# A change to a kernel

A Trainium2 kernel in Tile. Each change is traced through the code before it is run; then its result is given, and at the end why.

## The inputs

From the reference program:

~~~python
kernel_name = 'mk_seq_postln_d1_jaxref_r4_7acbf6'
~~~

The reference program's inputs, by name, type and shape:

~~~text
L0_attn_x: float32 [8, 1024, 256]
L0_attn_norm_w: float32 [256]
L0_attn_W_in: float32 [1024, 256]
L0_attn_conv_w: float32 [512, 1, 4]
L0_attn_conv_b: float32 [512]
L0_attn_W_dt: float32 [512, 512]
L0_attn_b_dt: float32 [512]
L0_attn_W_B: float32 [16, 512]
L0_attn_W_C: float32 [16, 512]
L0_attn_A_log: float32 [512, 16]
L0_attn_D_param: float32 [512]
L0_attn_W_out: float32 [256, 512]
L0_attn_residual_scale: float32 []
L0_ffn_w_router: float32 [256, 8]
L0_ffn_w1: float32 [8, 256, 1024]
L0_ffn_b1: float32 [8, 1024]
L0_ffn_w2: float32 [8, 1024, 256]
L0_ffn_b2: float32 [8, 256]
~~~

## The kernel

This version passes the check below. Parts that the changes do not touch are left out, as marked.

~~~python
from contextlib import ExitStack
import concourse.bass as bass
import concourse.tile as tile
from concourse import mybir
from concourse.masks import make_identity
from concourse._compat import with_exitstack
F32 = mybir.dt.float32
I32 = mybir.dt.int32
AF = mybir.ActivationFunctionType
ALU = mybir.AluOpType
AX = mybir.AxisListType
PSUM = bass.MemoryType.PSUM
DRAM = bass.MemoryType.DRAM
P = 128
NB = 4
NC = 4
NS = 16
CN = NC * NS
CH = 10
KCONV = 4
SL = CH + 1
TW = 20
TM = TW + 1
NE = 8
CAPACITY = int(1.5 * 4 * 512 * 2 / NE)
S_CW, S_CB, S_BDT, S_D, S_NW, S_AL, S_RS = 0, 16, 20, 24, 28, 30, 94
S_ALL = 95
@with_exitstack
def mamba_then_moe(ctx, tc, x, w_in, w_dt, w_bc, w_out, small, w_r, w1, b1, w2, b2, out, capacity=CAPACITY):
    nc = tc.nc
    B, L, DM = x.shape
    KM = DM // P
    G = B // NB
    NTOK = B * L
    NT = NTOK // P
    HF = w1.shape[2]
    NH = HF // P
    NSLOT = NE * capacity
    dram = ctx.enter_context(tc.tile_pool(name="dram", bufs=1, space=DRAM))
    x1_d = dram.tile([NTOK, DM], F32, tag="x1_d", name="x1_d")
    lg_d = dram.tile([NTOK, NE], F32, tag="lg_d", name="lg_d")
    ein_d = dram.tile([NSLOT, DM], F32, tag="ein_d", name="ein_d")
    eo_d = dram.tile([NSLOT, DM], F32, tag="eo_d", name="eo_d")
    const = ctx.enter_context(tc.tile_pool(name="const", bufs=1))
    ident = const.tile([P, P], F32, tag="ident", name="ident")
    make_identity(nc, ident)
    ones = const.tile([P, P], F32, tag="ones", name="ones")
    nc.gpsimd.memset(ones, 1.0)
    tri = const.tile([P, P], F32, tag="tri", name="tri")
# ... lines 50 to 54 left out
    desc = const.tile([P, NE], F32, tag="desc", name="desc")
    for e in range(NE):
        nc.gpsimd.memset(desc[:, e : e + 1], float(NE - e))
    eps_ln = const.tile([P, 1], F32, tag="eps_ln", name="eps_ln")
    nc.gpsimd.memset(eps_ln, 1e-5)
    gates = const.tile([P, 2, NT], F32, tag="gates", name="gates")
    slot_g = const.tile([P, 2, NT], I32, tag="slot_g", name="slot_g")
    carry = const.tile([P, NE], F32, tag="carry", name="carry")
    nc.gpsimd.memset(carry, 0.0)
    ps_mm = ctx.enter_context(tc.tile_pool(name="ps_mm", bufs=2, space=PSUM))
    def routing(g, route, rows):
        N = NT // 2
        t0 = g * N
        lg = route.tile([P, N, NE], F32, tag="lg", name=f"lg_{g}")
# ... lines 69 to 71 left out
        def wide(v):
            return v.unsqueeze(2).to_broadcast([P, N, NE])
        descb = desc.unsqueeze(1).to_broadcast([P, N, NE])
        def small_tile(tag):
            return route.tile([P, N], F32, tag=tag, name=f"{tag}_{g}")
        def big_tile(tag):
            return route.tile([P, N, NE], F32, tag=tag, name=f"{tag}_{g}")
# ... lines 79 to 105 left out
        flat = both.rearrange("p i e -> p (i e)")
        within = ps_mm.tile([P, 512], F32, tag="mm", name=f"within_{g}")
        total = ps_mm.tile([P, 512], F32, tag="mm", name=f"total_{g}")
        nc.tensor.matmul(within[:, : N * NE], tri, flat, start=True, stop=True)
        nc.tensor.matmul(total[:, : N * NE], ones, flat, start=True, stop=True)
        tot = route.tile([P, NE, N], F32, tag="tot", name=f"tot_{g}")
# ... lines 112 to 115 left out
        keep_on = route.tile([P, NE, N], F32, tag="keep_on", name=f"keep_on_{g}")
        nc.vector.memset(keep_on, 1.0)
        nc.vector.memset(keep_on[:, :, 0:1], 0.0)
        incl = route.tile([P, NE, N], F32, tag="incl", name=f"incl_{g}")
# ... lines 120 to 137 left out
        slot_s = route.tile([P, 2, N], I32, tag="slot_s", name=f"slot_s_{g}")
# ... lines 139 to 157 left out
        for i in range(N):
            row = rows.tile([P, DM], F32, tag="row", name=f"row_{g}_{i}")
# ... lines 160 to 169 left out
    with ExitStack() as mctx:
        wpool = mctx.enter_context(tc.tile_pool(name="wpool", bufs=1))
        big = mctx.enter_context(tc.tile_pool(name="big", bufs=1))
        pU = mctx.enter_context(tc.tile_pool(name="pU", bufs=4))
        p1 = mctx.enter_context(tc.tile_pool(name="p1", bufs=1))
        p2 = mctx.enter_context(tc.tile_pool(name="p2", bufs=2))
        dbc = mctx.enter_context(tc.tile_pool(name="dbc", bufs=3, space=DRAM))
        ps_u = mctx.enter_context(tc.tile_pool(name="ps_u", bufs=1, space=PSUM))
        ps_b = mctx.enter_context(tc.tile_pool(name="ps_b", bufs=1, space=PSUM))
        ps_y = mctx.enter_context(tc.tile_pool(name="ps_y", bufs=1, space=PSUM))
        ps_n = mctx.enter_context(tc.tile_pool(name="ps_n", bufs=1, space=PSUM))
        zero = p2.tile([P, DM], F32, tag="v", name="zero")
# ... lines 182 to 190 left out
        sm = wpool.tile([P, S_ALL], F32, tag="sm", name="sm")
        nc.sync.dma_start(out=sm, in_=small)
        w_in_sb = wpool.tile([P, KM, 2 * NC * P], F32, tag="w_in", name="w_in_sb")
        nc.sync.dma_start(out=w_in_sb, in_=w_in.rearrange("(k p) o -> p k o", p=P))
        w_dt_sb = wpool.tile([P, NC, NC * P], F32, tag="w_dt", name="w_dt_sb")
        nc.sync.dma_start(out=w_dt_sb, in_=w_dt.rearrange("(k p) o -> p k o", p=P))
        w_bc_sb = wpool.tile([P, NC, 48], F32, tag="w_bc", name="w_bc_sb")
        nc.sync.dma_start(out=w_bc_sb, in_=w_bc.rearrange("(k p) o -> p k o", p=P))
        w_out_sb = wpool.tile([P, NC, DM], F32, tag="w_out", name="w_out_sb")
        nc.sync.dma_start(out=w_out_sb, in_=w_out.rearrange("(k p) o -> p k o", p=P))
        w_r_sb = wpool.tile([P, KM, NE], F32, tag="w_r", name="w_r_sb")
        nc.sync.dma_start(out=w_r_sb, in_=w_r.rearrange("(k p) o -> p k o", p=P))
        brow = wpool.tile([P, P], F32, tag="brow", name="brow")
# ... lines 204 to 207 left out
        hd = wpool.tile([P, NC], F32, tag="hd", name="hd")
        def column(value, tag):
            t = wpool.tile([P, 1], F32, tag=tag, name=tag)
            nc.gpsimd.memset(t, value)
            return t
# ... lines 213 to 217 left out
        mhalf = wpool.tile([P, NB], F32, tag="mhalf", name="mhalf")
        nc.gpsimd.memset(mhalf, -0.5)
        bound = wpool.tile([P, P], F32, tag="bound", name="bound")
        nc.gpsimd.memset(bound, 1.0 / 400.0)
        a16 = wpool.tile([P, CN], F32, tag="a16", name="a16")
        nc.scalar.activation(a16, sm[:, S_AL : S_AL + CN], AF.Tanh, scale=0.5 / (5.0 + 1e-8))
        nc.scalar.activation(a16, a16, AF.Exp, scale=10.0)
        nc.vector.tensor_scalar(a16, a16, -0.5 / (8.0 + 1e-8), None, ALU.mult)
        scl = wpool.tile([P, 1], F32, tag="scl", name="scl")
# ... lines 227 to 235 left out
        taps = wpool.tile([P, NC * KCONV, P], F32, tag="taps", name="taps")
        for i in range(NC * KCONV):
            nc.vector.tensor_scalar(taps[:, i, :], ident, sm[:, S_CW + i : S_CW + i + 1], None, ALU.mult)
        NDA = 8
        dAs = []
        for i in range(NDA):
            d = big.tile([P, NS * NB, SL], F32, tag=f"dA{i}", name=f"dA{i}")
# ... lines 243 to 245 left out
        for i in range(2):
            t = wpool.tile([48, TW // CH, G, NB, SL], F32, tag=f"cst{i}", name=f"cst{i}")
            nc.vector.memset(t, 1.0)
            cst.append(t)
        windows = [(tb, min(TM, L - tb), min(TW, L - tb)) for tb in range(0, L, TW)]
        NW = len(windows)
        QW = TW // CH * G * NC
        todo = []
        def at(time, what, *args):
            todo.append((time, len(todo), what, args))
        def view(t, n, T):
            return t[:, : n * B * T].rearrange("p (c t b) -> p c t b", c=n, b=B)
        W = [dict() for _ in windows]
        units = {}
        def mm(name):
            return ps_mm.tile([P, 512], F32, tag="mm", name=name)
        hist = (KCONV - 1) * B
        def tiles_of(w):
            S = B * windows[w][1]
            return [(lo, min(P, S - lo)) for lo in range(0, S, P)]
        def load(w):
            tb, T, ny = windows[w]
            W[w]["xt"] = []
            for lo, R in tiles_of(w):
                xt = p2.tile([P, DM], F32, tag="xt", name=f"xt_{w}_{lo}", bufs=3)
                nc.sync.dma_start(
                    out=xt[:R],
                    in_=x[:, tb + lo // B : tb + (lo + R) // B, :].rearrange("b t d -> t b d"),
                )
                W[w]["xt"].append(xt)
        def rms(w, step):
            r = W[w]
            if step == 0:
                r["xn"], r["ss"] = [], []
            for i, (lo, R) in enumerate(tiles_of(w)):
                if step == 0:
                    xn = p2.tile([P, DM], F32, tag="xn", name=f"xn_{w}_{lo}", bufs=2)
                    ss = p2.tile([P, 1], F32, tag="ss", name=f"ss_{w}_{lo}")
                    nc.scalar.activation(xn[:R], r["xt"][i][:R], AF.Square, accum_out=ss[:R])
                    r["xn"].append(xn)
                    r["ss"].append(ss)
                ss, xn = r["ss"][i], r["xn"][i]
                if step == 1:
                    nc.gpsimd.tensor_scalar(ss[:R], ss[:R], 1.0 / DM, 1e-6, ALU.mult, ALU.add)
                    nc.gpsimd.tensor_tensor(ss[:R], ss[:R], mhalf[:R, 0:1], ALU.pow)
                if step == 2:
                    nc.vector.tensor_scalar(xn[:R], r["xt"][i][:R], ss[:R], None, ALU.mult)
        def turn(w):
            r = W[w]
            S = B * windows[w][1]
            r["ptr"] = ptr = mm(f"ptr_{w}")
            for i, (lo, R) in enumerate(tiles_of(w)):
                for k in range(KM):
                    nc.tensor.transpose(
                        ptr[:, k * S + lo : k * S + lo + R],
                        r["xn"][i][:R, k * P : (k + 1) * P], ident[:R, :R],
                    )
        def turned(w):
            r = W[w]
            S = B * windows[w][1]
            r["xnT"] = xnT = p2.tile([P, KM * B * TM], F32, tag="xnT", name=f"xnT_{w}")
            for k in range(KM):
                nc.scalar.activation(
                    xnT[:, k * S : (k + 1) * S], r["ptr"][:, k * S : (k + 1) * S], AF.Copy,
                    scale=sm[:, S_NW + k : S_NW + k + 1],
                )
        def project(w, half):
            r = W[w]
            S = B * windows[w][1]
            r["pp", half] = pp = mm(f"pp_{w}_{half}")
            for i in range(2):
                o = 2 * half + i
# ... lines 318 to 324 left out
        def branch(w, half):
            r = W[w]
            S = B * windows[w][1]
            if half == 0:
                r["xb"] = xb = p1.tile([P, NC, hist + TM * B], F32, tag="xb", name=f"xb_{w}")
                if w == 0:
                    nc.gpsimd.memset(xb[:, :, 0:hist], 0.0)
                else:
                    nc.gpsimd.tensor_copy(xb[:, :, 0:hist], W[w - 1]["xh"])
            nc.scalar.copy(
                r["xb"][:, 2 * half : 2 * half + 2, hist : hist + S],
                r["pp", half][:, : 2 * S].rearrange("p (c x) -> p c x", c=2),
            )
            if half == 1 and w + 1 < NW:
                r["xh"] = p2.tile([P, NC, hist], F32, tag="xh", name=f"xh_{w}")
                nc.gpsimd.tensor_copy(r["xh"], r["xb"][:, :, TW * B : TW * B + hist])
        def gate(w, half):
            r = W[w]
            S = B * windows[w][1]
            if half == 0:
                r["sg"] = p2.tile([P, NC * B * TM], F32, tag="sg", name=f"sg_{w}")
            cut = r["sg"][:, half * 2 * S : (half + 1) * 2 * S]
            pp = r["pp", 2 + half]
            nc.scalar.activation(cut, pp[:, : 2 * S], AF.Tanh, scale=0.5)
            nc.vector.scalar_tensor_tensor(cut, cut, 1.0, pp[:, : 2 * S], ALU.add, ALU.mult)
        def convolve(w, c):
            r = W[w]
            S = B * windows[w][1]
            if c % 2 == 0:
                r["pc"] = mm(f"pc_{w}_{c}")
            out_c = r["pc"][:, c % 2 * S : (c % 2 + 1) * S]
            for k in range(KCONV):
                nc.tensor.matmul(
                    out_c, taps[:, c * KCONV + k, :], r["xb"][:, c, k * B : k * B + S],
                    start=(k == 0), stop=False,
                )
            nc.tensor.matmul(
                out_c, brow, ident[:, c : c + 1].to_broadcast([P, S]), start=False, stop=True
            )
        def convolved(w, half):
            r = W[w]
            S = B * windows[w][1]
            if half == 0:
                r["xc"] = p1.tile([P, NC * B * TM], F32, tag="xc", name=f"xc_{w}")
            cut = r["xc"][:, half * 2 * S : (half + 1) * 2 * S]
            nc.scalar.activation(cut, r["pc"][:, : 2 * S], AF.Tanh, scale=0.5)
            nc.vector.scalar_tensor_tensor(
                cut, cut, 1.0, r["pc"][:, : 2 * S], ALU.add, ALU.mult
            )
        def find_bc(w):
            r = W[w]
            S = B * windows[w][1]
            r["pb"] = pb = mm(f"pb_{w}")
            for k in range(NC):
                nc.tensor.matmul(
                    pb[:48, :S], w_bc_sb[:, k, :], r["xc"][:, k * S : (k + 1) * S],
                    start=(k == 0), stop=(k == NC - 1),
                )
        def spread_bc(w):
            tb, T, ny = windows[w]
            r = W[w]
            S = B * T
            nch = (ny + CH - 1) // CH
            pbv = r["pb"][:48, :S].rearrange("p (t g b) -> p g b t", g=G, b=NB)
            cs = cst[w % 2]
            r["b_d"] = dbc.tile([TW // CH, G, NS, NB, CH], F32, tag="b_d", name=f"b_d_{w}")
            r["c_d"] = dbc.tile([TW // CH, G, NS, NB, SL], F32, tag="c_d", name=f"c_d_{w}")
# ... lines 392 to 407 left out
            if w == 0:
                b0 = p1.tile([NS, B], F32, tag="b0", name="b0")
                nc.scalar.copy(b0, r["pb"][:NS, :B])
                b0_d = dbc.tile([NS, B], F32, tag="b0_d", name="b0_d")
                nc.sync.dma_start(out=b0_d, in_=b0)
                r["b0"] = p1.tile([P, NS, B], F32, tag="b0b", name="b0b")
# ... lines 414 to 417 left out
        def skip_of(w, c):
            r = W[w]
            S = B * windows[w][1]
            if c == 0:
                r["dx"] = p2.tile([P, NC * B * TM], F32, tag="dx", name=f"dx_{w}")
            nc.gpsimd.tensor_scalar(
                r["dx"][:, c * S : (c + 1) * S], r["xc"][:, c * S : (c + 1) * S],
                hd[:, c : c + 1], None, ALU.mult,
            )
        def find_dt(w, c):
            r = W[w]
            S = B * windows[w][1]
            if c % 2 == 0:
                r["pd"] = mm(f"pd_{w}_{c}")
            for k in range(NC):
                nc.tensor.matmul(
                    r["pd"][:, c % 2 * S : (c % 2 + 1) * S],
                    w_dt_sb[:, k, c * P : (c + 1) * P],
                    r["xc"][:, k * S : (k + 1) * S],
                    start=(k == 0), stop=(k == NC - 1),
                )
        def clip_dt(w, half):
            r = W[w]
            S = B * windows[w][1]
            if half == 0:
                r["sp"] = p1.tile([P, NC * B * TM], F32, tag="sp", name=f"sp_{w}")
            for i in range(2):
                c = 2 * half + i
                nc.vector.tensor_scalar(
                    r["sp"][:, c * S : (c + 1) * S], r["pd"][:, i * S : (i + 1) * S],
                    sm[:, S_BDT + c : S_BDT + c + 1], 30.0, ALU.add, ALU.min,
                )
        def softplus(w):
            sp = W[w]["sp"][:, : NC * B * windows[w][1]]
            nc.scalar.activation(sp, sp, AF.Exp)
            nc.scalar.activation(sp, sp, AF.Ln, bias=b_one)
            r = W[w]
            T = windows[w][1]
            r["dt"] = p1.tile([P, NC * B * TM], F32, tag="dt", name=f"dt_{w}")
            nc.scalar.activation(
                by_sequence(r["dt"], T), view(sp, NC, T).rearrange("p c t b -> p c b t"), AF.Tanh,
                scale=k_dt, bias=b_tanh,
            )
        def by_sequence(t, T):
            return t[:, : NC * B * T].rearrange("p (c b t) -> p c b t", c=NC, b=B)
        def finish_dt(w):
            dt = W[w]["dt"][:, : NC * B * windows[w][1]]
            nc.vector.tensor_scalar(dt, dt, 2.0 * r_dt, c_dt, ALU.mult, ALU.add)
        def weigh_x(w):
            r = W[w]
            T = windows[w][1]
            r["dtx"] = p2.tile([P, NC * B * TM], F32, tag="dtx", name=f"dtx_{w}")
            for c in range(NC):
                nc.gpsimd.tensor_tensor(
                    by_sequence(r["dtx"], T)[:, c],
                    by_sequence(r["dt"], T)[:, c],
                    view(r["xc"], NC, T)[:, c].rearrange("p t b -> p b t"),
                    ALU.mult,
                )
        NTH = 5
        n_th = 0
        def tanhs(w, c, n0, n1):
# ... lines 480 to 483 left out
            if n0 == 0:
                r["th", c] = big.tile(
# ... lines 486 to 497 left out
        def first_states():
            r = W[0]
            dtxv = by_sequence(r["dtx"], windows[0][1])
            for g in range(G):
                v = units[g, -1]
                v.U = pU.tile([P, CN, NB, SL], F32, tag="U", name=f"U_{g}_first")
                v.h_last = v.U[:, :, :, CH]
                seqs = slice(g * NB, (g + 1) * NB)
                for c in range(NC):
                    nc.gpsimd.tensor_tensor(
                        v.h_last[:, c * NS : (c + 1) * NS, :],
                        dtxv[:, c, seqs, 0].unsqueeze(1).to_broadcast([P, NS, NB]),
                        r["b0"][:, :, seqs],
                        ALU.mult,
                    )
                v.nm = f"{g}_first"
                for step in range(4):
                    norm(v, step)
        def norm(v, step):
            if step == 0:
                v.sq = p2.tile([P, NB, CN], F32, tag="sq", name=f"sq_{v.nm}", bufs=1)
                nc.gpsimd.tensor_tensor(
                    v.sq.rearrange("p b x -> p x b"), v.h_last, v.h_last, ALU.mult
                )
            elif step == 1:
                v.part = p2.tile([P, NB], F32, tag="part", name=f"part_{v.nm}")
                nc.vector.tensor_reduce(v.part, v.sq, AX.X, ALU.add)
            elif step == 2:
                v.total = mm(f"total_{v.nm}")
                nc.tensor.matmul(v.total[:, :NB], bound, v.part, start=True, stop=True)
            elif step == 3:
                v.f = p2.tile([P, NB], F32, tag="f", name=f"f_{v.nm}")
                nc.vector.tensor_scalar(v.f, v.total[:, :NB], 1e-18, None, ALU.add)
                nc.gpsimd.tensor_tensor(v.f, v.f, mhalf, ALU.pow)
            else:
                v.pn = ps_n.tile([P, NB], F32, tag="pn", name=f"pn_{v.nm}")
                nc.tensor.matmul(v.pn, ident, v.f, start=True, stop=True)
        n_dA = 0
        def expand(v, c):
            nonlocal n_dA
            dA = dAs[n_dA % NDA]
            n_dA += 1
            v.dA[c] = dA
            w, g, su = v.w, v.g, v.su
            if su < CH:
                nc.gpsimd.memset(dA[:, :, 1 + su :], 0.0)
            n = min(TW, windows[w][1] - 1)
            th = W[w]["th", c][:, :, : B * n].rearrange("p n (b t) -> p n b t", b=B)
            nc.scalar.activation(
                dA.rearrange("p (n b) t -> p n b t", b=NB)[:, :, :, 1 : 1 + su],
                th[:, :, g * NB : (g + 1) * NB, v.t0 : v.t0 + su], AF.Exp, scale=16.0,
            )
        def need_b(v):
            v.bb = p2.tile([P, NS * NB * CH], F32, tag="bb", name=f"bb_{v.nm}")
            nc.sync.dma_start(
                out=v.bb,
                in_=W[v.w]["b_d"][v.j, v.g].rearrange("n b t -> (n b t)").partition_broadcast(P),
            )
        def place_b(v):
            pb = ps_b.tile([P, 1024], F32, tag="pbc", name=f"pbc_{v.nm}")
            lo = 512 - NS * NB * CH // 2
            v.pb = pb[:, lo : lo + NS * NB * CH]
            nc.scalar.copy(v.pb, v.bb)
        def scan(v, c):
            if c == 0:
                v.U = pU.tile([P, CN, NB, SL], F32, tag="U", name=f"U_{v.nm}")
                v.h_last = v.U[:, :, :, CH]
            ut = ps_u.tile([P, 1024], F32, tag="u", name=f"u_{v.nm}_{c}")
# ... lines 566 to 590 left out
        def need_c(v):
            v.cb = p2.tile([P, NS * NB * SL], F32, tag="cb", name=f"cb_{v.nm}")
            nc.sync.dma_start(
                out=v.cb,
                in_=W[v.w]["c_d"][v.j, v.g].rearrange("n b t -> (n b t)").partition_broadcast(P),
            )
        def times_c(v, c):
            cut = v.U[:, c * NS : (c + 1) * NS].rearrange("p x b t -> p (x b t)")
            nc.gpsimd.tensor_tensor(cut, cut, v.cb, ALU.mult)
        def sum_rest(v, n0, n1):
            ty = v.ty
            if n0 == 0:
                py = ps_y.tile([P, 512], F32, tag="py", name=f"py_{v.nm}")
                v.py = py[:, : NC * NB * ty].rearrange("p (c b t) -> p c b t", c=NC, b=NB)
            Uc = v.U.rearrange("p (c n) b t -> p c n b t", n=NS)
            for n in range(n0, n1):
                nc.tensor.matmul(
                    v.py, ident, Uc[:, :, n, :, 0:ty], start=(n == 0), stop=False
                )
        def sum_last(v):
            ty = v.ty
            r = W[v.w]
            dxv = view(r["dx"], NC, windows[v.w][1]).rearrange("p c t b -> p c b t")
            dxv = dxv[:, :, v.g * NB : (v.g + 1) * NB, v.t0 : v.t0 + ty]
            nc.tensor.matmul(v.py, ident, dxv, start=False, stop=True)
        def gated(v):
            sgv = view(W[v.w]["sg"], NC, windows[v.w][1])
            sgv = sgv[:, :, v.t0 : v.t0 + v.ty, v.g * NB : (v.g + 1) * NB]
            nc.vector.tensor_tensor(sgv, sgv, v.py.rearrange("p c b t -> p c t b"), ALU.mult)
        def load_again(w, lo, R):
            tb = windows[w][0]
            v = p2.tile([P, DM], F32, tag="v", name=f"v_{w}_{lo}", bufs=2)
            nc.sync.dma_start(
                out=v[:R],
                in_=x[:, tb + lo // B : tb + (lo + R) // B, :].rearrange("b t d -> t b d"),
            )
            W[w]["v", lo] = v
        def leave(w, lo, R, step):
            tb, T, ny = windows[w]
            S = B * T
            r = W[w]
            nm = f"{w}_{lo}"
            v = r["v", lo]
            if step == 0:
                r["po", lo] = po = mm(f"po_{nm}")
                for c in range(NC):
                    nc.tensor.matmul(
                        po[:R, :DM], r["sg"][:, c * S + lo : c * S + lo + R], w_out_sb[:, c, :],
                        start=(c == 0), stop=(c == NC - 1),
                    )
            elif step == 1:
                nc.vector.scalar_tensor_tensor(
                    v[:R], r["po", lo][:R, :DM], scl[:R], v[:R], ALU.mult, ALU.add
                )
                st = p2.tile([P, 6], F32, tag="st", name=f"st_{nm}")
                nc.vector.bn_stats(st[:R], v[:R])
                r["mv", lo] = mv = p2.tile([P, 2], F32, tag="mv", name=f"mv_{nm}")
                nc.vector.bn_aggr(mv[:R], st[:R])
            elif step == 2:
                r["rs", lo] = rs = p2.tile([P, 1], F32, tag="rs", name=f"rs_{nm}")
                nc.gpsimd.tensor_scalar(rs[:R], r["mv", lo][:R, 1:2], 0.25e-5, None, ALU.add)
                nc.gpsimd.tensor_tensor(rs[:R], rs[:R], mhalf[:R, 0:1], ALU.pow)
            elif step == 3:
                nc.vector.tensor_scalar(
                    v[:R], v[:R], r["mv", lo][:R, 0:1], r["rs", lo][:R], ALU.subtract, ALU.mult
                )
                a, b = tb + lo // B, tb + (lo + R) // B
                nc.sync.dma_start(out=x1_d.rearrange("(b t) d -> t b d", b=B)[a:b], in_=v[:R])
            elif step == 4:
                r["pt", lo] = pt = mm(f"pt_{nm}")
                for k in range(KM):
                    nc.tensor.transpose(
                        pt[:, k * R : (k + 1) * R], v[:R, k * P : (k + 1) * P], ident[:R, :R]
                    )
            elif step == 5:
                r["vT", lo] = vT = p2.tile([P, KM * P], F32, tag="vT", name=f"vT_{nm}", bufs=1)
                nc.scalar.copy(vT[:, : KM * R], r["pt", lo][:, : KM * R])
            elif step == 6:
                r["pl", lo] = pl = mm(f"pl_{nm}")
                for k in range(KM):
                    nc.tensor.matmul(
                        pl[:R, :NE], r["vT", lo][:, k * R : (k + 1) * R], w_r_sb[:, k, :],
                        start=(k == 0), stop=(k == KM - 1),
                    )
            else:
                lgt = p2.tile([P, NE], F32, tag="lgt", name=f"lgt_{nm}")
                nc.scalar.copy(lgt[:R], r["pl", lo][:R, :NE])
                a, b = tb + lo // B, tb + (lo + R) // B
                nc.sync.dma_start(out=lg_d.rearrange("(b t) e -> t b e", b=B)[a:b], in_=lgt[:R])
        for w, (tb, T, ny) in enumerate(windows):
            t = w * QW
            nch = (ny + CH - 1) // CH
            at(t - 40, load, w)
            for i, d in enumerate((-31.7, -30.9, -28.6)):
                at(t + d, rms, w, i)
            at(t - 27.4, turn, w)
            at(t - 26.5, turned, w)
            at(t - 26.2, project, w, 0)
            at(t - 25.4, branch, w, 0)
            at(t - 25.2, project, w, 1)
            at(t - 24.4, branch, w, 1)
            for c, d in enumerate((-23.2, -22.2, -21.2, -20.2)):
                at(t + d, convolve, w, c)
            at(t - 21.4, convolved, w, 0)
            at(t - 19.4, convolved, w, 1)
            at(t - 19.2, find_bc, w)
            at(t - 18.4, spread_bc, w)
            for c, d in enumerate((-18.2, -17.2, -16.2, -15.2)):
                at(t + d, find_dt, w, c)
            at(t - 16.4, clip_dt, w, 0)
            at(t - 14.4, clip_dt, w, 1)
            for c in range(NC):
                at(t - 8.5 + 0.9 * c, skip_of, w, c)
# ... lines 704 to 710 left out
            for c in range(NC):
                for i in range(0, NS, 2):
                    at(t + starts[c] + (ends[c] - starts[c]) * i / NS, tanhs, w, c, i, i + 2)
            at(t + 1.2, project, w, 2)
            at(t + 2.0, gate, w, 0)
            at(t + 3.2, project, w, 3)
            at(t + 4.0, gate, w, 1)
            for i, (lo, R) in enumerate(
                (lo, min(P, B * ny - lo)) for lo in range(0, B * ny, P)
            ):
                at(t + 18, load_again, w, lo, R)
                for step, d in enumerate((24.4, 25.2, 25.6, 26.5, 27.2, 27.6, 28.4, 28.8)):
                    at(t + d + 1.2 * i, leave, w, lo, R, step)
            for j in range(nch):
                for g in range(G):
                    v = Unit()
                    v.w, v.j, v.g, v.nm = w, j, g, f"{g}_{w}_{j}"
                    v.t0 = j * CH
                    v.ty, v.su = min(CH, ny - v.t0), min(CH, T - 1 - v.t0)
                    v.dA = {}
                    last = tb + v.t0 + v.ty == L
                    n = w * (TW // CH) + j
                    units[g, n] = v
                    q = t + NC * (G * j + g)
                    def start(v=v, n=n):
                        v.before = units[v.g, n - 1]
                    at(q - 5.0, need_b, v)
                    at(q - 0.35, place_b, v)
# ... lines 739 to 744 left out
                    if not last:
                        for step, d in enumerate((4.1, 4.7, 4.9, 5.6, 7.3)):
                            at(q + d, norm, v, step)
                    for i in range(4):
                        at(q + 8.3 + i, sum_rest, v, i * NS // 4, (i + 1) * NS // 4)
                    at(q + 11.4, sum_last, v)
                    at(q + 11.7, gated, v)
        with tc.manual_schedule():
            for g in range(G):
                units[g, -1] = Unit()
                at(NC * g - 0.7, norm, units[g, -1], 4)
            todo.sort(key=lambda e: (e[0], e[1]))
            for _, _, what, args in todo:
                what(*args)
    with ExitStack() as rctx:
        route = rctx.enter_context(tc.tile_pool(name="route", bufs=2))
        rows = rctx.enter_context(tc.tile_pool(name="rows", bufs=4))
        for g in range(2):
            routing(g, route, rows)
    blk = next(n for n in (512, 384, 256, 128) if capacity % n == 0)
    NSB = blk // P
    with ExitStack() as ectx:
        wp = ectx.enter_context(tc.tile_pool(name="ew", bufs=2))
        hp = ectx.enter_context(tc.tile_pool(name="eh", bufs=2))
        ps_e = ectx.enter_context(tc.tile_pool(name="ps_e", bufs=4, space=PSUM))
        b1s = hp.tile([P, NE * NH], F32, tag="b1s", name="b1s", bufs=1)
        nc.sync.dma_start(out=b1s, in_=b1)
        for e in range(NE):
            w1s = wp.tile([P, KM, HF], F32, tag="w1s", name=f"w1s_{e}")
            nc.sync.dma_start(out=w1s, in_=w1[e].rearrange("(k p) h -> p k h", p=P))
            w2s = wp.tile([P, NH, DM], F32, tag="w2s", name=f"w2s_{e}")
            nc.scalar.dma_start(out=w2s, in_=w2[e].rearrange("(k p) o -> p k o", p=P))
            b2s = wp.tile([P, DM], F32, tag="b2s", name=f"b2s_{e}")
            nc.sync.dma_start(out=b2s, in_=b2[e].partition_broadcast(P))
            for t in range(capacity // blk):
                nm = f"{e}_{t}"
                at = e * capacity + t * blk
                xe = hp.tile([P, NSB, DM], F32, tag="xe", name=f"xe_{nm}", bufs=3)
# ... lines 783 to 785 left out
                xeT = hp.tile([P, KM, blk], F32, tag="xeT", name=f"xeT_{nm}")
                for k in range(KM):
                    pt = ps_mm.tile([P, 512], F32, tag="mm", name=f"ept_{nm}_{k}")
# ... lines 789 to 793 left out
                hT = hp.tile([P, NH, blk], F32, tag="hT", name=f"hT_{nm}")
                for c in range(NH):
                    ph = ps_e.tile([P, 512], F32, tag="ph", name=f"ph_{nm}_{c}")
# ... lines 797 to 806 left out
                oe = hp.tile([P, NSB, DM], F32, tag="oe", name=f"oe_{nm}")
                for s in range(NSB):
                    po = ps_mm.tile([P, 512], F32, tag="mm", name=f"epo_{nm}_{s}")
# ... lines 810 to 818 left out
    with tc.tile_pool(name="comb", bufs=4) as cp:
        for i in range(NT):
            row = cp.tile([P, DM], F32, tag="row1", name=f"row1_{i}")
            nc.sync.dma_start(out=row, in_=x1_d[i * P : (i + 1) * P, :])
            for k in range(2):
                got = cp.tile([P, DM], F32, tag=f"got{k}", name=f"got{k}_{i}")
# ... lines 825 to 835 left out
            st = cp.tile([P, 6], F32, tag="st2", name=f"st2_{i}")
            nc.vector.bn_stats(st, row)
            mv = cp.tile([P, 2], F32, tag="mv2", name=f"mv2_{i}")
            nc.vector.bn_aggr(mv, st)
            rs = cp.tile([P, 1], F32, tag="rs2", name=f"rs2_{i}")
# ... lines 841 to 846 left out
    def chunks(v, n):
        v = np.asarray(v)
        return v.reshape(n, P, -1).transpose(1, 0, 2).reshape(P, -1)
# ... lines 850 to 853 left out
    rs = np.broadcast_to(np.asarray(i["L0_attn_residual_scale"]).reshape(1, 1), (P, 1))
# ... lines 855 to 880 left out
def build(arrays, capacity=CAPACITY):
    import concourse.bacc as bacc
    nc = bacc.Bacc("TRN2", target_bir_lowering=False, num_devices=1)
    args = [
        nc.dram_tensor(f"in_{k}", a.shape, mybir.dt.from_np(a.dtype), kind="ExternalInput").ap()
        for k, a in arrays.items()
    ]
    B, L, DM = arrays["x"].shape
    out = nc.dram_tensor("out_y", (B * L, DM), F32, kind="ExternalOutput").ap()
    with tile.TileContext(nc) as tc:
        mamba_then_moe(tc, *args, out, capacity=capacity)
    return nc
def kernel(**inputs):
    import numpy as np
    from concourse.bass_utils import run_bass_kernel_spmd
    arrays = {k: np.ascontiguousarray(v) for k, v in laid_out(inputs).items()}
    nc = build(arrays)
    r = run_bass_kernel_spmd(nc, [{f"in_{k}": a for k, a in arrays.items()}], core_ids=[0])
    return r.results[0]["out_y"].reshape(arrays["x"].shape)
~~~

## The check

Each version is built for the chip and then run in the instruction-level simulator with its race detector on. The run must end, and the outputs must be finite and agree with the reference within bounds. A version can fail by a data race, a semaphore race, a deadlock, NaN or inf, wrong values, a read of memory that it has not written, or a refusal by the build. The simulator fills memory that was never written with NaN and refuses most reads of bytes that still belong to an earlier tile. Tile gives a tile its slot at its first write; tiles of one tag take their slots in the order in which the code first writes them, while other ready work may be reordered; a deadlock over slots is found when the kernel is built.

## Change 1, to the kernel above

~~~diff
--- before.py
+++ after.py
@@ -260,45 +260,59 @@
         def mm(name):
             return ps_mm.tile([P, 512], F32, tag="mm", name=name)
         hist = (KCONV - 1) * B
-        def tiles_of(w):
-            S = B * windows[w][1]
-            return [(lo, min(P, S - lo)) for lo in range(0, S, P)]
+        HR = B * TM // 2
         def load(w):
             tb, T, ny = windows[w]
-            W[w]["xt"] = []
-            for lo, R in tiles_of(w):
-                xt = p2.tile([P, DM], F32, tag="xt", name=f"xt_{w}_{lo}", bufs=3)
-                nc.sync.dma_start(
-                    out=xt[:R],
-                    in_=x[:, tb + lo // B : tb + (lo + R) // B, :].rearrange("b t d -> t b d"),
-                )
-                W[w]["xt"].append(xt)
+            R = B * T // 2
+            W[w]["xt"] = xt = p2.tile([HR, 2, DM], F32, tag="xt", name=f"xt_{w}")
+            xw = x[:, tb : tb + T, :].rearrange("b t d -> t b d")
+            for i in range(2):
+                fetch(xt, xw, R, i)
+        def fetch(rows, steps, R, i):
+            done = 0
+            while done < R:
+                step, b = divmod(i * R + done, B)
+                n = R - done if b == 0 and (R - done) % B == 0 else min(B - b, R - done)
+                if b == 0 and n >= B:
+                    n -= n % B
+                    nc.sync.dma_start(
+                        out=rows[done : done + n, i, :], in_=steps[step : step + n // B]
+                    )
+                else:
+                    nc.sync.dma_start(
+                        out=rows[done : done + n, i, :], in_=steps[step, b : b + n]
+                    )
+                done += n
         def rms(w, step):
             r = W[w]
+            R = B * windows[w][1] // 2
             if step == 0:
-                r["xn"], r["ss"] = [], []
-            for i, (lo, R) in enumerate(tiles_of(w)):
+                r["xn"] = p2.tile([HR, 2, DM], F32, tag="xn", name=f"xn_{w}", bufs=1)
+                r["ss"] = p2.tile([P, 2], F32, tag="ss", name=f"ss_{w}")
+            ss, xn, xt = r["ss"], r["xn"], r["xt"]
+            if step == 1:
+                nc.gpsimd.tensor_scalar(ss[:R], ss[:R], 1.0 / DM, 1e-6, ALU.mult, ALU.add)
+                nc.gpsimd.tensor_tensor(ss[:R], ss[:R], mhalf[:R, 0:2], ALU.pow)
+                return
+            for i in range(2):
                 if step == 0:
-                    xn = p2.tile([P, DM], F32, tag="xn", name=f"xn_{w}_{lo}", bufs=2)
-                    ss = p2.tile([P, 1], F32, tag="ss", name=f"ss_{w}_{lo}")
-                    nc.scalar.activation(xn[:R], r["xt"][i][:R], AF.Square, accum_out=ss[:R])
-                    r["xn"].append(xn)
-                    r["ss"].append(ss)
-                ss, xn = r["ss"][i], r["xn"][i]
-                if step == 1:
-                    nc.gpsimd.tensor_scalar(ss[:R], ss[:R], 1.0 / DM, 1e-6, ALU.mult, ALU.add)
-                    nc.gpsimd.tensor_tensor(ss[:R], ss[:R], mhalf[:R, 0:1], ALU.pow)
-                if step == 2:
-                    nc.vector.tensor_scalar(xn[:R], r["xt"][i][:R], ss[:R], None, ALU.mult)
+                    nc.scalar.activation(
+                        xn[:R, i], xt[:R, i], AF.Square, accum_out=ss[:R, i : i + 1]
+                    )
+                else:
+                    nc.scalar.activation(
+                        xn[:R, i], xt[:R, i], AF.Copy, scale=ss[:R, i : i + 1]
+                    )
         def turn(w):
             r = W[w]
             S = B * windows[w][1]
+            R = S // 2
             r["ptr"] = ptr = mm(f"ptr_{w}")
-            for i, (lo, R) in enumerate(tiles_of(w)):
+            for i in range(2):
                 for k in range(KM):
                     nc.tensor.transpose(
-                        ptr[:, k * S + lo : k * S + lo + R],
-                        r["xn"][i][:R, k * P : (k + 1) * P], ident[:R, :R],
+                        ptr[:, k * S + i * R : k * S + (i + 1) * R],
+                        r["xn"][:R, i, k * P : (k + 1) * P], ident[:R, :R],
                     )
         def turned(w):
             r = W[w]
@@ -338,21 +352,23 @@
             if half == 1 and w + 1 < NW:
                 r["xh"] = p2.tile([P, NC, hist], F32, tag="xh", name=f"xh_{w}")
                 nc.gpsimd.tensor_copy(r["xh"], r["xb"][:, :, TW * B : TW * B + hist])
-        def gate(w, half):
-            r = W[w]
-            S = B * windows[w][1]
-            if half == 0:
+        def gate(w, half, step):
+            r = W[w]
+            S = B * windows[w][1]
+            if half == 0 and step == 0:
                 r["sg"] = p2.tile([P, NC * B * TM], F32, tag="sg", name=f"sg_{w}")
             cut = r["sg"][:, half * 2 * S : (half + 1) * 2 * S]
             pp = r["pp", 2 + half]
-            nc.scalar.activation(cut, pp[:, : 2 * S], AF.Tanh, scale=0.5)
-            nc.vector.scalar_tensor_tensor(cut, cut, 1.0, pp[:, : 2 * S], ALU.add, ALU.mult)
+            if step == 0:
+                nc.scalar.activation(cut, pp[:, : 2 * S], AF.Tanh, scale=0.5)
+            else:
+                nc.vector.scalar_tensor_tensor(cut, cut, 1.0, pp[:, : 2 * S], ALU.add, ALU.mult)
         def convolve(w, c):
             r = W[w]
             S = B * windows[w][1]
             if c % 2 == 0:
-                r["pc"] = mm(f"pc_{w}_{c}")
-            out_c = r["pc"][:, c % 2 * S : (c % 2 + 1) * S]
+                r["pc", c // 2] = mm(f"pc_{w}_{c}")
+            out_c = r["pc", c // 2][:, c % 2 * S : (c % 2 + 1) * S]
             for k in range(KCONV):
                 nc.tensor.matmul(
                     out_c, taps[:, c * KCONV + k, :], r["xb"][:, c, k * B : k * B + S],
@@ -361,16 +377,17 @@
             nc.tensor.matmul(
                 out_c, brow, ident[:, c : c + 1].to_broadcast([P, S]), start=False, stop=True
             )
-        def convolved(w, half):
-            r = W[w]
-            S = B * windows[w][1]
-            if half == 0:
+        def convolved(w, half, step):
+            r = W[w]
+            S = B * windows[w][1]
+            if half == 0 and step == 0:
                 r["xc"] = p1.tile([P, NC * B * TM], F32, tag="xc", name=f"xc_{w}")
             cut = r["xc"][:, half * 2 * S : (half + 1) * 2 * S]
-            nc.scalar.activation(cut, r["pc"][:, : 2 * S], AF.Tanh, scale=0.5)
-            nc.vector.scalar_tensor_tensor(
-                cut, cut, 1.0, r["pc"][:, : 2 * S], ALU.add, ALU.mult
-            )
+            pc = r["pc", half]
+            if step == 0:
+                nc.scalar.activation(cut, pc[:, : 2 * S], AF.Tanh, scale=0.5)
+            else:
+                nc.vector.scalar_tensor_tensor(cut, cut, 1.0, pc[:, : 2 * S], ALU.add, ALU.mult)
         def find_bc(w):
             r = W[w]
             S = B * windows[w][1]
@@ -617,71 +634,92 @@
             sgv = view(W[v.w]["sg"], NC, windows[v.w][1])
             sgv = sgv[:, :, v.t0 : v.t0 + v.ty, v.g * NB : (v.g + 1) * NB]
             nc.vector.tensor_tensor(sgv, sgv, v.py.rearrange("p c b t -> p c t b"), ALU.mult)
-        def load_again(w, lo, R):
-            tb = windows[w][0]
-            v = p2.tile([P, DM], F32, tag="v", name=f"v_{w}_{lo}", bufs=2)
-            nc.sync.dma_start(
-                out=v[:R],
-                in_=x[:, tb + lo // B : tb + (lo + R) // B, :].rearrange("b t d -> t b d"),
-            )
-            W[w]["v", lo] = v
-        def leave(w, lo, R, step):
+        def load_again(w):
+            tb, T, ny = windows[w]
+            W[w]["v"] = v = p2.tile([HR, 2, DM], F32, tag="v", name=f"v_{w}")
+            xw = x[:, tb : tb + ny, :].rearrange("b t d -> t b d")
+            for i in range(2):
+                fetch(v, xw, B * ny // 2, i)
+        def leave(w, step):
             tb, T, ny = windows[w]
             S = B * T
             r = W[w]
-            nm = f"{w}_{lo}"
-            v = r["v", lo]
+            R = B * ny // 2
+            v = r["v"]
             if step == 0:
-                r["po", lo] = po = mm(f"po_{nm}")
-                for c in range(NC):
-                    nc.tensor.matmul(
-                        po[:R, :DM], r["sg"][:, c * S + lo : c * S + lo + R], w_out_sb[:, c, :],
-                        start=(c == 0), stop=(c == NC - 1),
-                    )
+                r["po"] = po = mm(f"po_{w}")
+                for i in range(2):
+                    for c in range(NC):
+                        nc.tensor.matmul(
+                            po[:R, i * DM : (i + 1) * DM],
+                            r["sg"][:, c * S + i * R : c * S + (i + 1) * R], w_out_sb[:, c, :],
+                            start=(c == 0), stop=(c == NC - 1),
+                        )
             elif step == 1:
+                flat = v[:R].rearrange("p i d -> p (i d)")
                 nc.vector.scalar_tensor_tensor(
-                    v[:R], r["po", lo][:R, :DM], scl[:R], v[:R], ALU.mult, ALU.add
-                )
-                st = p2.tile([P, 6], F32, tag="st", name=f"st_{nm}")
-                nc.vector.bn_stats(st[:R], v[:R])
-                r["mv", lo] = mv = p2.tile([P, 2], F32, tag="mv", name=f"mv_{nm}")
-                nc.vector.bn_aggr(mv[:R], st[:R])
+                    flat, r["po"][:R, : 2 * DM], scl[:R], flat, ALU.mult, ALU.add
+                )
+                st = p2.tile([P, 2, 6], F32, tag="st", name=f"st_{w}")
+                r["mv"] = mv = p2.tile([P, 2, 2], F32, tag="mv", name=f"mv_{w}")
+                for i in range(2):
+                    nc.vector.bn_stats(st[:R, i], v[:R, i])
+                for i in range(2):
+                    nc.vector.bn_aggr(mv[:R, i], st[:R, i])
             elif step == 2:
-                r["rs", lo] = rs = p2.tile([P, 1], F32, tag="rs", name=f"rs_{nm}")
-                nc.gpsimd.tensor_scalar(rs[:R], r["mv", lo][:R, 1:2], 0.25e-5, None, ALU.add)
-                nc.gpsimd.tensor_tensor(rs[:R], rs[:R], mhalf[:R, 0:1], ALU.pow)
+                r["rs"] = rs = p2.tile([P, 2], F32, tag="rs", name=f"rs_{w}")
+                r["mr"] = mr = p2.tile([P, 2], F32, tag="mr", name=f"mr_{w}")
+                mv = r["mv"]
+                nc.gpsimd.tensor_scalar(rs[:R], mv[:R, :, 1], 0.25e-5, None, ALU.add)
+                nc.gpsimd.tensor_tensor(rs[:R], rs[:R], mhalf[:R, 0:2], ALU.pow)
+                nc.gpsimd.tensor_tensor(mr[:R], rs[:R], mv[:R, :, 0], ALU.mult)
+                nc.gpsimd.tensor_scalar(mr[:R], mr[:R], -1.0, None, ALU.mult)
             elif step == 3:
-                nc.vector.tensor_scalar(
-                    v[:R], v[:R], r["mv", lo][:R, 0:1], r["rs", lo][:R], ALU.subtract, ALU.mult
-                )
-                a, b = tb + lo // B, tb + (lo + R) // B
-                nc.sync.dma_start(out=x1_d.rearrange("(b t) d -> t b d", b=B)[a:b], in_=v[:R])
+                for i in range(2):
+                    nc.scalar.activation(
+                        v[:R, i], v[:R, i], AF.Identity,
+                        scale=r["rs"][:R, i : i + 1], bias=r["mr"][:R, i : i + 1],
+                    )
+                n = ny // 2
+                for i in range(2):
+                    nc.sync.dma_start(
+                        out=x1_d.rearrange("(b t) d -> t b d", b=B)[tb + i * n : tb + (i + 1) * n],
+                        in_=v[:R, i],
+                    )
             elif step == 4:
-                r["pt", lo] = pt = mm(f"pt_{nm}")
-                for k in range(KM):
-                    nc.tensor.transpose(
-                        pt[:, k * R : (k + 1) * R], v[:R, k * P : (k + 1) * P], ident[:R, :R]
-                    )
+                r["pt"] = pt = mm(f"pt_{w}")
+                for i in range(2):
+                    for k in range(KM):
+                        nc.tensor.transpose(
+                            pt[:, (i * KM + k) * R : (i * KM + k + 1) * R],
+                            v[:R, i, k * P : (k + 1) * P], ident[:R, :R],
+                        )
             elif step == 5:
-                r["vT", lo] = vT = p2.tile([P, KM * P], F32, tag="vT", name=f"vT_{nm}", bufs=1)
-                nc.scalar.copy(vT[:, : KM * R], r["pt", lo][:, : KM * R])
+                r["vT"] = vT = p2.tile([P, 2 * KM * HR], F32, tag="vT", name=f"vT_{w}", bufs=1)
+                nc.scalar.copy(vT[:, : 2 * KM * R], r["pt"][:, : 2 * KM * R])
             elif step == 6:
-                r["pl", lo] = pl = mm(f"pl_{nm}")
-                for k in range(KM):
-                    nc.tensor.matmul(
-                        pl[:R, :NE], r["vT", lo][:, k * R : (k + 1) * R], w_r_sb[:, k, :],
-                        start=(k == 0), stop=(k == KM - 1),
-                    )
+                r["pl"] = pl = mm(f"pl_{w}")
+                for i in range(2):
+                    for k in range(KM):
+                        nc.tensor.matmul(
+                            pl[:R, i * NE : (i + 1) * NE],
+                            r["vT"][:, (i * KM + k) * R : (i * KM + k + 1) * R], w_r_sb[:, k, :],
+                            start=(k == 0), stop=(k == KM - 1),
+                        )
             else:
-                lgt = p2.tile([P, NE], F32, tag="lgt", name=f"lgt_{nm}")
-                nc.scalar.copy(lgt[:R], r["pl", lo][:R, :NE])
-                a, b = tb + lo // B, tb + (lo + R) // B
-                nc.sync.dma_start(out=lg_d.rearrange("(b t) e -> t b e", b=B)[a:b], in_=lgt[:R])
+                lgt = p2.tile([P, 2, NE], F32, tag="lgt", name=f"lgt_{w}")
+                nc.scalar.copy(lgt[:R].rearrange("p i e -> p (i e)"), r["pl"][:R, : 2 * NE])
+                n = ny // 2
+                for i in range(2):
+                    nc.sync.dma_start(
+                        out=lg_d.rearrange("(b t) e -> t b e", b=B)[tb + i * n : tb + (i + 1) * n],
+                        in_=lgt[:R, i],
+                    )
         for w, (tb, T, ny) in enumerate(windows):
             t = w * QW
             nch = (ny + CH - 1) // CH
             at(t - 40, load, w)
-            for i, d in enumerate((-31.7, -30.9, -28.6)):
+            for i, d in enumerate((-31.7, -30.9, -28.2)):
                 at(t + d, rms, w, i)
             at(t - 27.4, turn, w)
             at(t - 26.5, turned, w)
@@ -691,13 +729,15 @@
             at(t - 24.4, branch, w, 1)
             for c, d in enumerate((-23.2, -22.2, -21.2, -20.2)):
                 at(t + d, convolve, w, c)
-            at(t - 21.4, convolved, w, 0)
-            at(t - 19.4, convolved, w, 1)
-            at(t - 19.2, find_bc, w)
-            at(t - 18.4, spread_bc, w)
-            for c, d in enumerate((-18.2, -17.2, -16.2, -15.2)):
+            at(t - 21.5, convolved, w, 0, 0)
+            at(t - 20.9, convolved, w, 0, 1)
+            at(t - 19.5, convolved, w, 1, 0)
+            at(t - 18.9, convolved, w, 1, 1)
+            at(t - 18.8, find_bc, w)
+            at(t - 17.8, spread_bc, w)
+            for c, d in enumerate((-17.8, -16.8, -15.8, -14.9)):
                 at(t + d, find_dt, w, c)
-            at(t - 16.4, clip_dt, w, 0)
+            at(t - 15.9, clip_dt, w, 0)
             at(t - 14.4, clip_dt, w, 1)
             for c in range(NC):
                 at(t - 8.5 + 0.9 * c, skip_of, w, c)
@@ -711,16 +751,15 @@
             for c in range(NC):
                 for i in range(0, NS, 2):
                     at(t + starts[c] + (ends[c] - starts[c]) * i / NS, tanhs, w, c, i, i + 2)
-            at(t + 1.2, project, w, 2)
-            at(t + 2.0, gate, w, 0)
-            at(t + 3.2, project, w, 3)
-            at(t + 4.0, gate, w, 1)
-            for i, (lo, R) in enumerate(
-                (lo, min(P, B * ny - lo)) for lo in range(0, B * ny, P)
-            ):
-                at(t + 18, load_again, w, lo, R)
-                for step, d in enumerate((24.4, 25.2, 25.6, 26.5, 27.2, 27.6, 28.4, 28.8)):
-                    at(t + d + 1.2 * i, leave, w, lo, R, step)
+            at(t + 2.4, project, w, 2)
+            at(t + 3.5, gate, w, 0, 0)
+            at(t + 4.1, gate, w, 0, 1)
+            at(t + 3.6, project, w, 3)
+            at(t + 4.5, gate, w, 1, 0)
+            at(t + 5.1, gate, w, 1, 1)
+            at(t + 18, load_again, w)
+            for step, d in enumerate((24.4, 25.9, 26.3, 27.3, 28.2, 28.8, 29.6, 30.2)):
+                at(t + d, leave, w, step)
             for j in range(nch):
                 for g in range(G):
                     v = Unit()
@@ -743,16 +782,16 @@
                         at(q + c, scan, v, c)
                         at(q + c + 4.2, times_c, v, c)
                     if not last:
-                        for step, d in enumerate((4.1, 4.7, 4.9, 5.6, 7.3)):
+                        for step, d in enumerate((4.1, 4.7, 4.95, 5.7, 7.5)):
                             at(q + d, norm, v, step)
                     for i in range(4):
-                        at(q + 8.3 + i, sum_rest, v, i * NS // 4, (i + 1) * NS // 4)
-                    at(q + 11.4, sum_last, v)
-                    at(q + 11.7, gated, v)
+                        at(q + 8.6 + i, sum_rest, v, i * NS // 4, (i + 1) * NS // 4)
+                    at(q + 11.75, sum_last, v)
+                    at(q + 12.2, gated, v)
         with tc.manual_schedule():
             for g in range(G):
                 units[g, -1] = Unit()
-                at(NC * g - 0.7, norm, units[g, -1], 4)
+                at(NC * g - 0.5, norm, units[g, -1], 4)
             todo.sort(key=lambda e: (e[0], e[1]))
             for _, _, what, args in todo:
                 what(*args)
~~~

### Trace

1. Hunks in order.
 - `tiles_of` goes. `HR = B * TM // 2`, `fetch` and one `xt` tile `[HR, 2, DM]` (tag `xt`, 2 bufs) come in.
 - `rms` uses one `xn` (1 buf) and `ss[P, 2]`; step 2 moves from VectorE to ScalarE.
 - `turn` indexes halves of R = S // 2.
 - `gate` and `convolved` split into a ScalarE step and a VectorE step. `pc` becomes keyed by half.
 - `load_again` and `leave` handle both halves in one tile. `po`, `pt` and `pl` are one tag-`mm` PSUM tile each. `mr` is new, and normalisation moves to ScalarE.
 - The times of `rms`, `convolved`, `find_bc`, `spread_bc`, `find_dt`, `clip_dt`, `project`, `gate`, `leave`, `norm`, `sum_rest`, `sum_last`, `gated` and the first `norm` step 4 change.
 - Partly left out: `laid_out`, `project`, `routing`, `scan`, `spread_bc`, `tanhs`. They are not guessed at.

2. Shapes. `S_NW` holds columns 28 and 29, so KM = 2 and DM = 256. 2·S must fit 512 columns with S = 21·B, so B is 4, 8 or at most 12. The 128-row tiling of the old code suggests B = 8: G = 2, S = 168, HR = 84, QW = 16.

3. Does `fetch` cover every row once? With B = 8, R = 84, i = 0: (84 - done) % 8 is 4 on every trip, so n = 8 for done = 0..72. At done = 80, n = min(8, 4) = 4, which takes the `else` with `steps[10, 0:4]`. For i = 1: divmod(84, 8) = (10, 4), n = 4 gives `steps[10, 4:8]`. Then done = 4, (11, 0), n = 80, `steps[11:21]`. All 84 rows are written, and step 21 is the exact end. For `load_again` R = 80 and both halves start at b = 0, so each is one DMA. This closes.

4. Does odd `ny` break `n = ny // 2` in `leave`? Full windows have ny = 20, so n = 10 and R = 80 = 10·8. With L = 1024 (`L0_attn_x`), the last window starts at 1020 and has ny = 4. Both are even, so `[tb + i * n : tb + (i + 1) * n]` matches `v[:R, i]`.

5. PSUM widths. `po` uses 2·256 = 512 columns, exactly one bank. `pt` uses 4·80 = 320. `pl` uses 16. The groups in `po` are sequential: half 0 finishes before half 1 starts. The Trainium skill's PSUM page says a first matmul clears bits, not data, so half 0 keeps its sums.

6. `mr` = -rs·mean. `AF.Identity` with scale `rs` and bias `mr` gives (v - mean)·rs. GpSimd touches only SBUF here (`rs`, `mr`, `mv`). `mhalf[:R, 0:2]` is inside NB = 4 columns. Operands are legal.

7. Names: `r["pc", half]` is written by `convolve` with c // 2. Half 0 is read at -21.5 after c = 1 at -22.2, and half 1 at -19.5 after c = 3 at -20.2. At -17.8 `spread_bc` and `find_dt` 0 tie, and `spread_bc` is appended first. The names resolve.

8. SBUF slots: `xt` lives -40 to -28.2, 11.8 units against two bufs at QW = 16. `xn` lives -31.7 to -27.4, 4.3 units with one buf. `v` lives 18 to 28.2 with two. These close.

9. Slots of tag `mm`: `ps_mm` has bufs=2, and `po`, `pc`, `pp`, `ptr`, `pb`, `pd`, `pt`, `pl` and `total` share them. Around `project` 3: it is written at t + 3.6 and last read by VectorE at `gate` (1, 1), t + 5.1. `turn` of a later window falls at 4.6 mod 16, and `norm` step 2 at q + 4.95 with q = t. So the third tile's matmul at 4.95 waits for VectorE at 5.1. VectorE's printed work up to 5.1 needs nothing from TensorE after 4.95. That forward wait can be met.

10. Around `leave` step 0. `po` is first written at t + 24.4. `convolve` 0 of the window starting at t + 48 is at t + 48 - 23.2 = t + 24.8, and 48 is three windows of 16 (six of 8 for B = 4). `norm` step 2 for the unit with q = t + 20 is at t + 24.95. So the TensorE order is `po`, `pc` half 0, then `v.total`: three tiles for two slots. `total` can be written only once `po` or that `pc` is released.

11. When is `po` released? Its reader is `nc.vector.scalar_tensor_tensor(flat, r["po"][:R, : 2 * DM], ...)` in step 1, now at t + 25.9. The same unit's `norm` step 3 is `nc.vector.tensor_scalar(v.f, v.total[:, :NB], ...)` at q + 5.7 = t + 25.7. Both are VectorE, and the `total` reader stands first. It needs the matmul of t + 24.95, which needs the slot of `po`, whose reader stands behind it.

12. Can `pc` half 0 free a slot instead? Its readers are `convolved` (0, 0) at t + 26.5 and (0, 1) at t + 27.1. They need `convolve` 1 at t + 48 - 22.2 = t + 25.8, a TensorE instruction queued behind the blocked `total` matmul. So no.

13. Does something earlier leave a third slot? The pool has two banks of this tag, and neither `po` nor `pc` has been read out at 24.95. The timing before the change had the same three tiles at 24.4, 24.8 and 24.9, but `po` was read at 25.2, ahead of the `total` reader at 25.6. That release could happen while TensorE waited. Moving step 1 from 25.2 to 25.9 reversed the order against 25.7.

14. Could reordering free it? The scheduler may move other ready work, and the `po` reader is ready. But the list is emitted under `with tc.manual_schedule():` after `todo.sort`, whose name and finely placed times say that each engine keeps the written order. With the order kept, VectorE 25.7 waits on TensorE 24.95, which waits on VectorE 25.9: a cycle. How strictly the builder keeps that order is not shown, so some doubt remains.

15. Does the case occur? With QW = 16 and L = 1024 there are 52 windows. Window 0 has `leave` at 24.4, window 3's `convolve` at 24.8, and the unit at q = 20 (window 1) is not the last. It occurs at the first `leave`.

16. Remaining places: `pt` [28.2, 28.8] and `pl` [29.6, 30.2] are read by ScalarE. `pc` half 1 [26.8, 29.1] overlaps `pt`, which makes two. `pb` at 29.2 and `total` at 28.95 follow, with waits on readers at 28.8 and 29.1 that need nothing later. No further cycle appears there.

17. Weighing: arithmetic, shapes and names hold. The slot cycle among `po`, `pc` half 0 and `total` arises at the first window's `leave`, and is met when the kernel is built. The forecast is a deadlock over the `mm` slots.

Verdict before the run: it deadlocks (chance of passing: 14 in 100).

### Result

The version deadlocked.

~~~text
DeadlockException: Deadlock detected!
Tile total_1_1_0_1237 (needed by I-1238, InstMatmult from kernel.py::544) is waiting for a slot of tag 'mm' of pool 'ps_mm' (bufs=2); all of that tag's slots are held by pc_3_0_1231, po_0_1210.
If the tiles on a line above must be live at the same time, raise bufs= for their tag or give some of them another tag.
  line 936, in kernel: nc = build(arrays)
  line 929, in build: with tile.TileContext(nc) as tc:
~~~

## Trying a fix

Steps 10 to 12 found this: `total_1_1_0` is the matmul at 24.95, while `po_0` and `pc_3_0` hold both `mm` slots. The late `leave` step 1 at 25.9 is the fault; its VectorE read of `po` must precede the `total` read at 25.7, as 25.2 does.

~~~diff
--- before.py
+++ after.py
@@ -759,5 +759,5 @@
             at(t + 5.1, gate, w, 1, 1)
             at(t + 18, load_again, w)
-            for step, d in enumerate((24.4, 25.9, 26.3, 27.3, 28.2, 28.8, 29.6, 30.2)):
+            for step, d in enumerate((24.4, 25.2, 26.3, 27.3, 28.2, 28.8, 29.6, 30.2)):
                 at(t + d, leave, w, step)
             for j in range(nch):
~~~

VectorE can now release `po` before it waits for `total`, so the matmul at 24.95 gets a slot. Later, `pc` half 1, `pt`, `total`, `pb`, `pl` and `pd` each find a slot whose reader needs no later matmul; `pl` at 29.6 waits for the `total` reader at 29.7. The risks are a value fault that the build error hid, and left-out work in `scan` or `spread_bc`. A pass is likely. Chance of passing: 85 in 100.

The patched version passed the check.

The run confirms that the one time is enough: the check passes with all other parts of the change kept. It is simulator evidence, as the patched version was not run on a chip. The patch cures the fault by taking the read of `po` out of the cycle. It gives up the later place of `leave` step 1; by the printed times one between 25.2 and 25.7 could also serve, which no run tested.

## Why change 1 failed

The rule comes from the message (two slots, both held) and from the written order under `manual_schedule`: when all slots of a tag are held, at least one of the held tiles must be able to finish without the tile that waits. A held tile cannot do so if one of its readers stands, on its engine, behind a reader of the waiting tile (`po` here), or if it still needs work that is queued behind the waiting tile's write (`pc` half 0 here, which needs `convolve` 1). In the original kernel the `po` reader at 25.2 stood before the `total` reader at 25.6. The message names the three tiles but not the two VectorE readers; the printed code shows those, and the patched version, which changes only their order, passed.

On a chip. The build stops while the instructions are being ordered, so no program exists and nothing reaches a chip.

The trace in hindsight. The forecast was right. Steps 10 to 12 decided it, and step 13 found the reversal correctly. Step 14 left open how strictly the written order is kept; the deadlock, and the pass once a single time was moved back, show that enough of it is kept for this cycle. The choice of B = 8 in step 2 was an inference; the tile names in the message fit QW = 16. The closures in steps 9 and 16 rest on the printed lines only, since the engines of the left-out `scan` lines are not shown; the patched version passed with those times unchanged.

To carry over. When emission times in a manually scheduled kernel are shifted, list for each shared PSUM tag the tiles live at each new write. Where all slots are held, check that at least one held tile can be written and read to its end without the new tile, following the order of every engine on the way. If another slot comes free in that way, a late reader of one held tile does no harm to this write.
